# A change to a kernel

A Trainium2 kernel in raw Bass. Each change is traced through the code before it is run; then its result is given, and at the end why.

## The inputs

The reference program's inputs, by name, type and shape:

~~~text
x: float32 [8, 1024, 128]
adj: int32 [8, 1024, 1024]
L0_gnn_W: float32 [256, 128]
L0_gnn_b: float32 [128]
L1_gnn_Wqkv: float32 [384, 128]
L1_gnn_bqkv: float32 [384]
L1_gnn_Wo: float32 [128, 128]
L1_gnn_bo: float32 [128]
L1_gnn_ln1_g: float32 [128]
L1_gnn_ln1_b: float32 [128]
L1_gnn_W1: float32 [512, 128]
L1_gnn_b1: float32 [512]
L1_gnn_W2: float32 [128, 512]
L1_gnn_b2: float32 [128]
L1_gnn_ln2_g: float32 [128]
L1_gnn_ln2_b: float32 [128]
~~~

## The kernel

This version passes the check below. Parts that the changes do not touch are left out, as marked.

~~~python
import concourse.bass as bass
from concourse import mybir
from contextlib import ExitStack
fp32 = mybir.dt.float32
bf16 = mybir.dt.bfloat16
fp16 = mybir.dt.float16
i32 = mybir.dt.int32
ALU = mybir.AluOpType
ACT = mybir.ActivationFunctionType
AX = mybir.AxisListType
B, N, C = 8, 1024, 128
P = 128
T = N // P
HALF = N // 2
TH = T // 2
S = 25
LW = 32
DEST, COUNT = 25, 26
HEADS, D = 8, 16
DFF = 4 * C
FC = DFF // P
# ... lines 22 to 24 left out
GROUP = 4
SPAN = P // GROUP
VW = D + 1
# ... lines 28 to 31 left out
CW = N // CHUNKS
MAGIC = float(0x5F3759DF)
# ... lines 34 to 47 stand in the diff
    def __init__(self, eng, sem):
        self.eng, self.sem, self.n = eng, sem, 0
    def step(self, ins):
        ins.then_inc(self.sem, 1)
        self.n += 1
    def settle(self):
        self.eng.wait_ge(self.sem, self.n)
    def link(self, ins):
        self.step(ins)
        self.settle()
def program(nc, x, adj, L0_W, L0_b, Wqkv, bqkv, Wo, bo, ln1_g, ln1_b, W1, b1, W2, b2, ln2_g, ln2_b, out):
    h_rows = nc.dram_tensor("h_rows", [B * (N + 1), C], fp32).ap()
    lists = [nc.dram_tensor("neighbour_lists%d" % k, [N, LW], i32).ap() for k in range(2)]
    pooled = [nc.dram_tensor("pooled_rows%d" % k, [N, C], fp32).ap() for k in range(2)]
    ctx = ExitStack()
    with ctx:
        def sb(name, shape, dt=fp32):
            return ctx.enter_context(nc.sbuf_tensor(name, shape, dt))
        def sem(name):
            return ctx.enter_context(nc.semaphore(name))
        identf = sb("identf", [P, P])
        identb = sb("identb", [P, P], bf16)
# ... lines 70 to 90 stand in the diff
        adj_t = sb("adj_t", [P, 2, N], i32)
        adj_m = sb("adj_m", [P, N], i32)
        keys = sb("keys", [P, T, N], fp16)
# ... lines 94 to 123 left out
        h2T = sb("h2T", [P, N])
# ... lines 125 to 127 left out
        q_near = sb("q_near", [P, 2, HALF])
        q_far = sb("q_far", [P, 2, 2, HALF])
        k_g0 = sb("k_g0", [P, N])
        k_g1 = sb("k_g1", [P, 2, N])
        va = sb("va", [P, 2, GROUP, T, VW])
        v_rows = sb("v_rows", [P, HEADS, T, VW])
        m1 = sb("m1", [P, T, N], bf16)
        barred = sb("barred", [P, T, N], bf16)
        probs = sb("probs", [P, 2, GROUP, HALF])
# ... lines 137 to 155 stand in the diff
        s_setup = sem("setup")
        s_setup_dve = sem("setup_dve")
        s_w_in = sem("w_in")
        s_wT_ready = sem("wT_ready")
# ... lines 160 to 165 stand in the diff
        s_adj_in1 = sem("adj_in1")
        s_adj_used = sem("adj_used")
# ... lines 168 to 182 left out
        s_more = [[sem("more%d_%d" % (f, t)) for t in range(T)] for f in range(B)]
# ... lines 184 to 198 left out
        s_v_sb = sem("v_sb")
        s_va_in0 = sem("va_in0")
# ... lines 201 to 206 stand in the diff
        s_gscores = sem("gscores")
        s_gmax = sem("gmax")
# ... lines 209 to 233 left out
        s_out_ready = sem("out_ready")
        s_out_stored = sem("out_stored")
# ... lines 236 to 242 stand in the diff
            return t.rearrange("(t p) c -> p t c", p=P)
        def graph(t, g):
            return rows_of(t[g, :, :])
        def table(g):
            return h_rows[g * (N + 1):g * (N + 1) + N, :]
        def keys_of(g, f, kt):
            cols = slice(kt * P, (kt + 1) * P)
# ... lines 250 to 261 stand in the diff
                spans.append(nba[:, i % 2, lo:min(hi, NA), :])
            if hi > NA:
                spans.append(nbb[:, max(lo, NA) - NA:hi - NA, :])
            return spans
        with nc.Block() as block:
            @block.sync
            def _(sp):
                def load_weights():
                    sp.dma_start(w_l0[:, :, :], L0_W.rearrange("(a p) o -> p a o", p=P)).then_inc(s_w_in, 16)
                    for j in range(3):
                        sp.dma_start(wstage[:, j * C:(j + 1) * C], Wqkv[j * C:(j + 1) * C, :]).then_inc(s_w_in, 16)
                    sp.dma_start(wstage[:, 3 * C:4 * C], Wo[:, :]).then_inc(s_w_in, 16)
                    for j in range(FC):
                        sp.dma_start(wstage[:, (4 + j) * C:(5 + j) * C], W1[j * C:(j + 1) * C, :]).then_inc(s_w_in, 16)
# ... lines 276 to 282 stand in the diff
                    for a in range(2):
# ... lines 284 to 294 stand in the diff
                    if i >= 2:
                        sp.wait_ge(s_adj_used, i - 1)
                    sp.dma_start(adj_t[:, t % 2, :], adj[l, t * P:(t + 1) * P, :]).then_inc(ADJ[t % 2], 16)
                def load_shift(g, qh):
                    sp.wait_ge(s_nflag, g + 1)
                    wide = sp.value_load(nflag_i[0:1, g % 2:g % 2 + 1], min_val=0, max_val=1)
                    with sp.If(wide > 0):
# ... lines 302 to 308 stand in the diff
                def turn_values(f, hg):
                    sp.wait_ge(s_v_sb, 2 * f + 2)
                    if f:
                        sp.wait_ge(s_pv, STEPS * f - (0 if hg else T))
                    for a in range(GROUP):
                        at = a * SPAN
                        h = hg * GROUP + a
                        sp.dma_start(va[0:P - at, hg, a, :, :], v_rows[at:P, h, :, :]).then_inc(VA[hg], 16)
                        if a:
                            sp.dma_start(va[P - at:P, hg, a, :, :], v_rows[0:at, h, :, :]).then_inc(VA[hg], 16)
# ... lines 319 to 374 left out
                sp.wait_ge(s_out_stored, 32 * B)
            @block.gpsimd
            def _(pool):
                pool.memset(identf[:, :], 0.0)
                pool.memset(identb[:, :], 0.0)
                pool.memset(negident[:, :], 0.0)
# ... lines 381 to 406 stand in the diff
                    pool.dma_start(lsorted[:, k, :, :], rows_of(lists[k])).then_inc(s_lists_in, 16)
                def scatter_lists(r):
# ... lines 409 to 466 left out
            def _(dve):
# ... lines 468 to 475 left out
                def inverse_roots(mv, w, tiles=(0, T)):
# ... lines 477 to 490 left out
                    ch.step(nc.vector.tensor_scalar(w[:, 4, :], w[:, 2, :], -1.0, None, ALU.mult))
                    return nc.vector.tensor_tensor(w[:, 3, :], mv[:, :, 0], w[:, 2, :], ALU.mult)
                def setup():
                    nc.vector.memset(lst[:, :, :], 0)
                    nc.vector.memset(cb[:, :], 0.0).then_inc(s_setup_dve, 1)
                    dve.wait_ge(s_setup, 2)
                    nc.vector.tensor_copy(prio[:, :], adj_m[:, :])
                    nc.vector.tensor_copy(level[:, :], level_i[:, :]).then_inc(s_setup_dve, 1)
                    dve.wait_ge(s_setup_dve, 2)
# ... lines 500 to 506 stand in the diff
                    ch.link(nc.vector.tensor_copy(stage_part[:, 1, :, :], stage_rows))
                    ch.link(nc.vector.tensor_copy(bias_t[32:33, :, :], stage_part[32:33, 1, :, :]))
                    ch.link(nc.vector.tensor_tensor(bias_t[64:65, :, :], stage_rows[64:65, :, :], stage_part[64:65, 1, :, :], ALU.subtract))
                    ch.link(nc.vector.tensor_scalar(diag1[:, :], identf[:, :], g1c[:, 0:1], None, ALU.mult))
                    dve.wait_ge(s_b1_ready, 1)
                    nc.vector.tensor_tensor(b1c[:, :], b1c[:, :], m[:, 0, 0:FC], ALU.add).then_inc(s_bias_ready, 1)
                def list_tile(l, t):
                    dve.wait_ge(ADJ[t % 2], 16 * (TH * l + t // 2 + 1))
                    nc.vector.scalar_tensor_tensor(out=keys[:, t, :], in0=adj_t[:, t % 2, :], scalar=0.0, in1=prio[:, :],
                                                   op0=ALU.not_equal, op1=ALU.mult).then_inc(s_adj_used, 1)
# ... lines 517 to 535 left out
                def find_crowded():
                    eighth = cand[:, :, :].rearrange("p t (c k) -> p t c k", k=8)[:, :, :, 7]
                    ch.link(nc.vector.tensor_reduce(full[:, 1:1 + T], eighth, AX.X, ALU.max))
                    nc.vector.tensor_reduce(full[:, 0:1], full[:, 1:1 + T], AX.X, ALU.max).then_inc(s_full_ready, 1)
                def crowded_tiles(r):
# ... lines 541 to 544 left out
                    with dve.If(again > 0):
                        for t in range(T):
                            key = keys[:, t, :]
                            for k in range(4):
                                v = vals[:, t, 8 * k:8 * k + 8]
                                at = 8 * T * r + 8 * t + 2 * k
# ... lines 551 to 577 left out
                def pool_tile(f, t):
# ... lines 579 to 589 left out
                    def further(level):
                        lo, hi = BASE[t], CUTS[t][level]
                        at = ch.n
# ... lines 593 to 611 left out
                    at = ch.n
                    with dve.If(n > BASE[t]):
                        further(0)
                    with dve.Else():
                        dve.sem_inc(s_chain, ch.n - at)
                    ch.settle()
                    dve.sem_inc(s_pooled, 1)
                def context(g, u):
                    qh, hg = divmod(u, 2)
# ... lines 621 to 625 left out
                    nc.vector.tensor_tensor(o, c[:, :, :, 0:D], rd, ALU.mult).then_inc(s_ctxn, 1)
                def residual(p):
                    for h in range(2):
                        dve.wait_ge(s_proj_ready, 2 * p + h + 1)
                        k = slice(h * TH, (h + 1) * TH)
                        nc.vector.scalar_tensor_tensor(out=y[:, k, :], in0=h2[:, p % 2, k, :], scalar=0.0,
                                                       in1=m[:, h, :].rearrange("p (t c) -> p t c", t=TH), op0=ALU.max, op1=ALU.add).then_inc(s_y_ready, 1)
                    dve.wait_ge(s_y_ready, 2 * p + 2)
                    moments(lambda t: y[:, t, :], st3, mv3)
                    ch.link(inverse_roots(mv3, nw3))
                    for t in range(T):
                        nc.vector.tensor_scalar(y[:, t, :], y[:, t, :], nw3[:, 4, t:t + 1], nw3[:, 3, t:t + 1], ALU.mult, ALU.add).then_inc(s_n_ready, 1)
                def finish(p, h):
                    tiles = (h * TH, (h + 1) * TH)
                    k = slice(*tiles)
                    def ffn(t):
                        return m[:, h, t % TH * C:(t % TH + 1) * C]
# ... lines 643 to 649 stand in the diff
                        nc.vector.tensor_scalar(y2[:, t, :], ffn(t), nw4[:, 4, t:t + 1], nw4[:, 3, t:t + 1], ALU.mult, ALU.add).then_inc(s_ffn_used, 1)
                    dve.wait_ge(s_ffn_used, T * p + (h + 1) * TH)
                    ch.link(nc.vector.tensor_tensor(y2[:, k, :], y2[:, k, :], rows[:, G2:G2 + 1, :].to_broadcast([P, TH, C]), ALU.mult))
                    dve.wait_ge(s_x1b, p + 1)
                    nc.vector.tensor_tensor(y2[:, k, :], y2[:, k, :], x1[:, p % 2, k, :], ALU.add).then_inc(s_out_ready, 1)
                def linear(f):
                    dve.wait_ge(s_x1_in, 32 * (f + 1))
                    for h in range(2):
                        dve.wait_ge(s_lin_ready, 2 * f + h + 1)
                        v = x1[:, f % 2, h * TH:(h + 1) * TH, :]
                        nc.vector.scalar_tensor_tensor(out=v, in0=m[:, h, :].rearrange("p (t c) -> p t c", t=TH), scalar=0.0, in1=v,
                                                       op0=ALU.max, op1=ALU.add).then_inc(s_lin_used, 1)
                    dve.wait_ge(s_lin_used, 2 * f + 2)
                    moments(lambda t: x1[:, f % 2, t, :], st2, mv2)
                    ch.link(inverse_roots(mv2, nw2))
                    for h in range(2):
# ... lines 666 to 691 stand in the diff
                def wide_maxima(g, qh):
                    dve.wait_ge(s_nflag, g + 1)
                    wide = dve.value_load(nflag_i[0:1, g % 2:g % 2 + 1], min_val=0, max_val=1)
                    count = HEADS * TH
                    at = (2 * g + qh) * count
                    with dve.If(wide > 0):
                        for i in range(count):
                            dve.wait_ge(s_gscores, at + i + 1)
                            nc.vector.tensor_reduce(shift[:, i:i + 1], sc[:, 2 * (i % 2):2 * (i % 2) + 2, :].rearrange("p a n -> p (a n)"),
                                                    AX.X, ALU.max).then_inc(s_gmax, 1)
                        dve.wait_ge(s_gmax, at + count)
                        nc.vector.tensor_scalar(shift[:, :], shift[:, :], -1.0, None, ALU.mult).then_inc(s_gshift, 1)
                        dve.wait_ge(s_gshift_row, 2 * g + qh + 1)
                        nc.vector.tensor_copy(shf[:, :], sc[0:count, 0, 0:P]).then_inc(s_gshift, 1)
# ... lines 706 to 709 left out
                for s in range(-3, B + 1):
# ... lines 711 to 743 left out
                    late = live(f) and not live(g)
# ... lines 745 to 762 left out
                    if live(l) and not late:
                        list_tile(l, 4)
                    if live(r):
# ... lines 766 to 782 stand in the diff
                            list_tile(l, t + 1)
# ... lines 784 to 789 left out
            def _(act):
                def setup():
# ... lines 792 to 799 stand in the diff
                    nc.scalar.activation(stage_w1, sc[:, 1, :], ACT.Copy)
                    nc.scalar.activation(w1T[:, :], sc[:, 1, :], ACT.Copy, scale=g1c[:, 0:1]).then_inc(s_wT_sb, 1)
                    act.wait_ge(s_wT_ready, 3)
                    nc.scalar.activation(w2T[:, :, :], sc[:, 2, :].rearrange("p (c o) -> p c o", c=FC), ACT.Copy).then_inc(s_wT_sb, 1)
                def half_out(dst, bank, ready, n, done, func=ACT.Copy):
                    act.wait_ge(ready, n)
                    nc.scalar.activation(dst, m[:, bank, :], func).then_inc(done, 1)
                def halves_out(dst, g, ready, done, func=ACT.Copy):
                    for h in range(2):
                        half_out(dst[:, h * HALF:(h + 1) * HALF], h, ready, 2 * g + h + 1, done, func)
                def bar(g, kt, bank, half, counts, done):
                    act.wait_ge(counts, T * g + kt + 1)
                    nc.scalar.activation(barred[:, kt, half * HALF:(half + 1) * HALF], m[:, bank, :], ACT.Relu, bias=1.0, scale=-1.0).then_inc(done, 1)
                def exps(g, n):
                    i = STEPS * g + n
                    for pair in range(2):
# ... lines 816 to 818 left out
                        nc.scalar.activation(probs[:, i % 2, 2 * pair:2 * pair + 2, :], sc[:, 2 * pair:2 * pair + 2, :], ACT.Exp, scale=SCALE).then_inc(s_probs, 1)
                def context_out(g, u):
# ... lines 821 to 823 left out
                    nc.scalar.activation(ctx_raw[:, :], cb[:, :], ACT.Copy).then_inc(s_ctx_sb, 1)
# ... lines 825 to 834 left out
                def first_norm(l, t):
                    if t == 0:
                        act.wait_ge(s_rstd1, l + 1)
                    nc.scalar.activation(xh[:, t, :], xh[:, t, :], ACT.Relu, bias=nw1[:, 3, t:t + 1], scale=nw1[:, 4, t:t + 1]).then_inc(s_h_ready, 1)
                def hidden(p, c, bank):
                    half, k = divmod(c, FC)
                    act.wait_ge(s_hid_ready, 2 * FC * p + c + 1)
                    if half and k == 0:
# ... lines 843 to 851 stand in the diff
                        act.wait_ge(s_va_in0, VA_LOADS * f)
                        act.wait_ge(s_va_in1, VA_LOADS * f)
                    nc.scalar.activation(v_rows[:, :, h * TH:(h + 1) * TH, 0:D].rearrange("p g t d -> p t g d"),
                                         m[:, h, :].rearrange("p (t g d) -> p t g d", t=TH, d=D), ACT.Copy).then_inc(s_v_sb, 1)
# ... lines 856 to 858 left out
                for s in range(-3, B + 1):
                    g, p, f, r, l = s, s - 1, s + 1, s + 2, s + 3
                    for n in range(STEPS):
# ... lines 862 to 882 left out
                        if live(f):
                            if n in (18, 19):
                                h = n - 18
                                half_out(hT[:, h * HALF:(h + 1) * HALF], 0, s_hT_ready, 2 * f + h + 1, s_hT_sb)
                            for kt, bank in NEAR_AT.get(n, ()):
# ... lines 888 to 890 left out
                            if n == 25:
                                if p >= 0:
                                    act.wait_ge(s_out_stored, 32 * (p + 1))
                                halves_out(h2T, f, s_h2T_ready, s_h2T_sb, ACT.Relu)
# ... lines 895 to 902 stand in the diff
                def refill(bank):
                    if freed[bank]:
                        pe.wait_ge(*freed[bank])
                def bias_rows(bank, j):
                    nc.tensor.matmul(m[:, bank, :], onesb[:, :], bias_t[:, j:j + 1, :].to_broadcast([P, TH, C]), start=True, stop=False)
                def transposes(bank, src, done):
                    refill(bank)
                    for t in range(TH):
                        last = nc.tensor.transpose(m[:, bank, t * C:(t + 1) * C], src[:, t, :], identf[:, :])
                    last.then_inc(done, 1)
                def setup():
                    pe.wait_ge(s_w_in, W_LOADS)
                    pe.wait_ge(s_setup, 3)
                    for g in range(3):
                        for j in range(4):
                            k = 4 * g + j
                            last = nc.tensor.transpose(sc[:, g, j * C:(j + 1) * C], wstage[:, k * C:(k + 1) * C], identf[:, :])
                        last.then_inc(s_wT_ready, 1)
                    pe.wait_ge(s_wT_sb, 3)
                    for c in range(FC):
# ... lines 923 to 928 stand in the diff
                    o = m[:, bank, :]
                    nc.tensor.matmul(o, identb[:, :], m1[:, kt, half * HALF:(half + 1) * HALF], start=True, stop=False)
                    if kt // TH == half:
                        a = kt % TH * P
                        nc.tensor.matmul(o[:, a:a + P], identb[:, :], identb[:, :], start=False, stop=False)
                    for j in range(TH):
                        last = nc.tensor.matmul(o[:, j * P:(j + 1) * P], m1[:, half * TH + j, kt * P:(kt + 1) * P], identb[:, :],
                                                start=False, stop=(j == TH - 1))
                    last.then_inc(counts, 1)
                def rank_counts(r):
                    pe.wait_ge(s_rank_in, r + 1)
                    refill(2)
                    for t in range(T):
# ... lines 942 to 945 left out
                        last = nc.tensor.matmul(o, before[:, :], onehot[:, t, :], start=False, stop=True)
                    last.then_inc(s_rank_counts, 1)
                    freed[2] = (s_ranks, 2 * (r + 1))
                def wide_scores(g, qh, hint):
# ... lines 950 to 957 left out
                    with nc.body("calm_%d_%d" % (g, qh), valid_engines=[mybir.EngineType.PE]):
                        pe.sem_inc(s_gscores, HEADS * TH)
# ... lines 960 to 962 left out
                def wide_pass(g, qh):
                    count = HEADS * TH
                    at = (2 * g + qh) * count
                    pe.wait_ge(s_far_ready if qh else s_near_ready, T * (g + 1))
                    for i in range(count):
# ... lines 968 to 972 left out
                        for kt in range(T):
                            o = sc[:, 2 * (i % 2) + kt // TH, kt % TH * P:(kt % TH + 1) * P]
                            nc.tensor.matmul(o, q[a:a + SPAN, tq * P:(tq + 1) * P], keys_of(h // GROUP, g, kt)[a:a + SPAN, :], start=True, stop=False)
                            cols = slice(qh * HALF + tq * P, qh * HALF + (tq + 1) * P)
                            for c in range(GROUP):
                                b = (c + h) % GROUP
                                last = nc.tensor.matmul(o[:, c * SPAN:(c + 1) * SPAN], barred[:, kt, cols], negident[:, b * SPAN:(b + 1) * SPAN],
# ... lines 980 to 985 left out
                def scores(g, n):
                    i = STEPS * g + n
                    u, kt = divmod(n, T)
                    qh, hg = divmod(u, 2)
# ... lines 990 to 1001 left out
                    for a in range(GROUP):
                        for c in range(GROUP):
                            b = slice((c + a) % GROUP * SPAN, ((c + a) % GROUP + 1) * SPAN)
                            last = nc.tensor.matmul(sc[c * SPAN:(c + 1) * SPAN, a, :], negident[b, b], barred[b, kt, qh * HALF:(qh + 1) * HALF],
# ... lines 1006 to 1008 left out
                def contexts(i):
# ... lines 1010 to 1018 left out
                    for a in range(GROUP):
                        last = nc.tensor.matmul(cb[a * SPAN:a * SPAN + VW, :], va[:, u % 2, a, kt, :], probs[:, i % 2, a, :],
                                                start=(kt == 0), stop=(kt == T - 1))
                    last.then_inc(s_pv, 1)
                def context_rows(g, u):
                    pe.wait_ge(s_ctx_sb, UNITS * g + u + 1)
                    refill(2)
                    for t in range(TH):
                        last = nc.tensor.transpose(m[:, 2, t * P:(t + 1) * P], ctx_raw[:, t * P:(t + 1) * P], identf[:, :])
                    last.then_inc(s_ctx_rows, 1)
                    freed[2] = (s_ctxn, UNITS * g + u + 1)
                def project(p, h):
# ... lines 1031 to 1033 left out
                    for t in range(TH):
                        cols = slice((h * TH + t) * P, (h * TH + t + 1) * P)
                        last = nc.tensor.matmul(m[:, h, t * C:(t + 1) * C], turned[:, cols], woT[:, :], start=False, stop=(t == TH - 1))
                    last.then_inc(s_proj_ready, 1)
                    freed[h] = (s_y_ready, 2 * p + h + 1)
                def hidden(p, c, bank):
                    half, k = divmod(c, FC)
                    pe.wait_ge(s_nT_sb, 2 * p + half + 1)
                    refill(bank)
                    nc.tensor.matmul(m[:, bank, :], w1T[:, k * P:(k + 1) * P], turned[:, half * HALF:(half + 1) * HALF], start=True, stop=True).then_inc(s_hid_ready, 1)
                    freed[bank] = (s_hid_sb, 2 * FC * p + c + 1)
                def forward(p, half, part):
# ... lines 1046 to 1048 left out
                    pe.wait_ge(s_hid_sb, 2 * FC * p + (half + 1) * FC)
                    for t in range(2 * part, 2 * part + 2):
                        o = m[:, half, t * C:(t + 1) * C]
                        cols = slice((half * TH + t) * P, (half * TH + t + 1) * P)
                        nc.tensor.matmul(o, turned[:, cols], diag1[:, :], start=False, stop=False)
                        for k in range(FC):
                            last = nc.tensor.matmul(o, hid[:, k, t * P:(t + 1) * P], w2T[:, k, :], start=False, stop=(t == TH - 1 and k == FC - 1))
                    if part:
                        last.then_inc(s_ffn_ready, 1)
                    freed[half] = (s_ffn_used, T * p + (half + 1) * TH)
                def linear(f, h):
# ... lines 1060 to 1063 left out
                    for t in range(TH):
                        cols = slice((h * TH + t) * P, (h * TH + t + 1) * P)
                        o = m[:, h, t * C:(t + 1) * C]
                        nc.tensor.matmul(o, hT[:, cols], w_l0[:, 0, :], start=False, stop=False)
                        last = nc.tensor.matmul(o, aT[:, cols], w_l0[:, 1, :], start=False, stop=(t == TH - 1))
                    last.then_inc(s_lin_ready, 1)
                    freed[h] = (s_lin_used, 2 * f + h + 1)
# ... lines 1071 to 1100 stand in the diff
                    for n in range(STEPS):
                        i = STEPS * g + n
# ... lines 1103 to 1118 left out
                        if live(p):
# ... lines 1120 to 1126 left out
                            if n == 8:
                                for h in range(2):
                                    pe.wait_ge(s_n_ready, T * p + (h + 1) * TH)
                                    transposes(h, y[:, h * TH:(h + 1) * TH, :], s_nT_ready)
                                    freed[h] = (s_nT_sb, 2 * p + h + 1)
                            for c, bank in HID_AT.get(n, ()):
# ... lines 1133 to 1138 stand in the diff
                                refill(2)
                                nc.tensor.transpose(m[0:1, 2, 0:P], full[:, 0:1], identf[:, :]).then_inc(s_full_rows, 1)
                                freed[2] = (s_rank_in, r + 1)
                            if n == 7:
                                rank_counts(r)
                        if live(f):
# ... lines 1145 to 1152 left out
                            if n == 20:
                                pe.wait_ge(s_ag_in, 16 * (f + 1))
                                for h in range(2):
                                    transposes(h, ag[:, h * TH:(h + 1) * TH, :], s_aT_ready)
                                    freed[h] = (s_aT_sb, 2 * f + h + 1)
                            if n in (21, 22):
                                linear(f, n - 21)
                            if n == 25:
                                for h in range(2):
                                    pe.wait_ge(s_h2_ready, 2 * f + h + 1)
                                    transposes(h, h2[:, f % 2, h * TH:(h + 1) * TH, :], s_h2T_ready)
# ... lines 1164 to 1177 stand in the diff
_OUTS = [((B, N, C), 'float32')]
# ... lines 1179 to 1195 left out
~~~

## The check

Each version is built for the chip and then run in the instruction-level simulator with its race detector on. The run must end, and the outputs must be finite and agree with the reference within bounds. A version can fail by a data race, a semaphore race, a deadlock, NaN or inf, wrong values, a read of memory that it has not written, or a refusal by the build. The simulator fills memory that was never written with NaN and refuses most reads of bytes that still belong to an earlier tile. The race detector takes semaphore waits and drains, with what follows from them, as order. Queue order serves between TensorE's matmuls and transposes, except in the row-tile case below; on another engine it does not order a compute instruction's write after an earlier compute instruction's read, whatever the distance. It also counts as data races, when nothing orders them, two engines on one PSUM bank and 32-partition quadrant, reads included; two matmuls from different row tiles of one tiling mode into one bank and quadrant; and two Pool instructions in which different Q7 cores both read or both write the same 16 partitions, the cores being counted from each operand's start partition. A wait on an engine's compute instruction covers its earlier compute instructions. Most reads of SBUF or PSUM bytes last written under another tensor's name are refused, padding included.

## Change 1, to the kernel above

~~~diff
--- before.py
+++ after.py
@@ -34,14 +34,15 @@
 NA = 13
 BASE = [16, 11, 10, 9, 8, 7, 6, 5]
 CUTS = [[18, 20, S], [12, S], [11, S], [10, S], [9, S], [8, S], [7, S], [6, S]]
-L0B, BO, B12, BV = range(4)
+L0B, BO, B12 = range(3)
 G2, B2R = range(2)
-PROJECTIONS = [(0, 0, 0), (1, 0, 0), (1, 0, 1), (0, 1, 0), (1, 1, 0), (1, 1, 1), (0, 0, 1), (0, 1, 1)]
+PROJECTIONS = [(0, 0), (1, 0), (1, 1), (0, 1)]
 FAR_AT = {0: [(0, 0), (1, 1)], 1: [(2, 0)], 2: [(3, 1), (4, 0)], 4: [(5, 1)], 5: [(6, 2)], 6: [(7, 2)]}
 NEAR_AT = {17: [(0, 2), (1, 0)], 20: [(2, 2)], 21: [(3, 2)], 23: [(4, 2)], 24: [(5, 2), (6, 0)], 25: [(7, 2)]}
 HID_AT = {9: [(0, 0), (1, 1)], 10: [(2, 0), (3, 1)], 13: [(4, 1), (5, 2)], 14: [(6, 1), (7, 2)]}
 FFN_AT = {11: (0, 0), 12: (0, 1), 15: (1, 0), 16: (1, 1)}
-PROJ_AT = {26: [(0, 0), (1, 1)], 27: [(2, 0), (3, 1)], 28: [(4, 2), (5, 0)], 29: [(6, 1), (7, 2)]}
+PROJ_AT = {26: (0, 0), 27: (1, 1), 28: (2, 0), 29: (3, 1)}
+PROJ_BANK = dict(PROJ_AT.values())
 MASK_AT = {7: 0, 9: 1, 11: 2, 13: 3, 15: 4, 17: 5, 19: 6, 21: 7}
 AGGS = 4
 class Chain:
@@ -70,21 +71,24 @@
         negident = sb("negident", [P, P], bf16)
         before = sb("before", [P, P], bf16)
         onesb = sb("onesb", [P, P], bf16)
-        head_sum = sb("head_sum", [P, GROUP])
+        head_sum = sb("head_sum", [P, GROUP, 2])
+        packed = sb("packed_rows", [P, 2])
         prio = sb("prio", [P, N], fp16)
         node_i = sb("node_i", [P, T], i32)
         level_i = sb("level_i", [P, COUNT], i32)
         level = sb("level", [P, COUNT])
         w_l0 = sb("w_l0", [P, 2, C])
-        wqk = sb("wqk", [P, 2, 2, P])
+        wqk = sb("wqk", [P, 2, P])
         wv = sb("wv", [P, C])
         woT = sb("woT", [P, C])
         w1T = sb("w1T", [P, DFF])
         w2T = sb("w2T", [P, FC, C])
         diag1 = sb("diag1", [P, C])
-        bias_t = sb("bias_tiles", [P, 4, C], bf16)
+        bias_t = sb("bias_tiles", [P, 3, C], bf16)
         rows = sb("bias_rows", [P, 2, C])
         bqk = sb("bqk", [P, 2, 2])
+        bqk_abs = sb("bqk_abs", [P, 2, 2])
+        bvc = sb("bvc", [P, 1])
         b1c = sb("b1c", [P, FC])
         g1c = sb("g1c", [P, 2])
         xh = sb("xh", [P, T, C])
@@ -137,19 +141,20 @@
         ctx_raw = sb("ctx_raw", [P, HALF])
         rden = sb("rden", [P, TH, GROUP])
         ctxn = sb("ctxn", [P, T, C])
-        amax = sb("amax", [P, 2, 2, 2])
-        pmax = sb("pmax", [P, 2, 2])
-        prod = sb("prod", [P, 2])
+        amax = sb("amax", [P, 2, 2])
+        pmax = sb("pmax", [P, 2])
+        prod = sb("prod", [P, 1])
         nflag = sb("nflag", [2, 1])
         nflag_i = sb("nflag_i", [2, 2], i32)
         shift = sb("shift", [P, HEADS * TH])
         shf = sb("shf", [HEADS * TH, P])
         wstage = probs[:, :, :, :].rearrange("p j a n -> p (j a n)")
         stage_w1 = wstage[:, 2048:2560]
-        stage_rows = wstage[:, 2560:3072].rearrange("p (j c) -> p j c", j=4)
+        stage_rows = wstage[:, 2560:2944].rearrange("p (j c) -> p j c", j=3)
+        bv_wide = wstage[:, 2944:3072]
         stage_b2 = wstage[:, 3072:3200]
         zero_rows = wstage[0:B, 3712:3840]
-        stage_part = wstage[:, 3200:3712].bitcast(bf16).rearrange("p (k j c) -> p k j c", k=2, j=4)
+        stage_part = wstage[:, 3200:3584].bitcast(bf16).rearrange("p (k j c) -> p k j c", k=2, j=3)
         sc = ctx.enter_context(nc.psum_tensor("sc", [P, 4, HALF], fp32))
         cb = ctx.enter_context(nc.psum_tensor("cb", [P, HALF], fp32))
         m = ctx.enter_context(nc.psum_tensor("m", [P, 3, HALF], fp32))
@@ -160,6 +165,8 @@
         s_wT_sb = sem("wT_sb")
         s_b1_ready = sem("b1_ready")
         s_bias_ready = sem("bias_ready")
+        s_bv_wide = sem("bv_wide")
+        s_bv_ready = sem("bv_ready")
         s_zero_out = sem("zero_out")
         s_chain = sem("dve_chain")
         s_adj_in0 = sem("adj_in0")
@@ -201,6 +208,7 @@
         s_va_in1 = sem("va_in1")
         s_qk_ready = sem("qk_ready")
         s_qk_sb = sem("qk_sb")
+        s_largest = sem("largest")
         s_prod_ready = sem("prod_ready")
         s_flag_row = sem("flag_row")
         s_nflag = sem("nflag")
@@ -236,7 +244,7 @@
         ADJ = [s_adj_in0, s_adj_in1]
         VA = [s_va_in0, s_va_in1]
         VA_LOADS = 16 * (2 * GROUP - 1)
-        W_LOADS = 16 * (1 + 3 + 1 + FC + 1 + 2 + 5 + 2 * 2 * GROUP + FC + 2)
+        W_LOADS = 16 * (1 + 3 + 1 + FC + 1 + 2 + 4 + 2 * 2 * GROUP + FC + 2 + 1)
         def live(g):
             return 0 <= g < B
         def rows_of(t):
@@ -250,12 +258,13 @@
             return k_g1[:, f % 2, cols] if g else k_g0[:, cols]
         def queries_of(g, f, qh):
             return q_far[:, f % 2, g, :] if qh else q_near[:, g, :]
-        def projected(j, f):
-            a, g, h = PROJECTIONS[j]
+        def projected(a, g, h, f):
             if a == 0:
                 return queries_of(g, f, h)
             cols = slice(h * HALF, (h + 1) * HALF)
             return k_g1[:, f % 2, cols] if g else k_g0[:, cols]
+        def first_row(h):
+            return h % GROUP * SPAN + h // GROUP * D
         def slots_of(t, i, lo, hi):
             spans = []
             if lo < NA:
@@ -276,7 +285,7 @@
                     sp.dma_start(wstage[:, 8 * C:12 * C], W2[:, :]).then_inc(s_w_in, 16)
                     for j, v in ((G2, ln2_g), (B2R, ln2_b)):
                         sp.dma_start(rows[:, j, :], v.rearrange("(a n) -> a n", a=1).to_broadcast([P, C])).then_inc(s_w_in, 16)
-                    for j, v in ((L0B, L0_b), (BO, bo), (B12, ln1_b), (BV, bqkv[2 * C:3 * C])):
+                    for j, v in ((L0B, L0_b), (BO, bo), (B12, ln1_b)):
                         sp.dma_start(stage_rows[:, j, :], v.rearrange("(a n) -> a n", a=1).to_broadcast([P, C])).then_inc(s_w_in, 16)
                     sp.dma_start(stage_b2, b2.rearrange("(a n) -> a n", a=1).to_broadcast([P, C])).then_inc(s_w_in, 16)
                     sp.wait_ge(s_setup, 3)
@@ -284,11 +293,13 @@
                         for g in range(2):
                             for h in range(GROUP):
                                 at = a * C + (g * GROUP + h) * D
-                                sp.dma_start(bqk[h * SPAN:h * SPAN + D, a, g:g + 1], bqkv[at:at + D].rearrange("(p a) -> p a", a=1)).then_inc(s_w_in, 16)
+                                row = first_row(g * GROUP + h)
+                                sp.dma_start(bqk[row:row + D, a, g:g + 1], bqkv[at:at + D].rearrange("(p a) -> p a", a=1)).then_inc(s_w_in, 16)
                     for j in range(FC):
                         sp.dma_start(b1c[:, j:j + 1], b1[j * C:(j + 1) * C].rearrange("(p a) -> p a", a=1)).then_inc(s_w_in, 16)
                     for j, v in ((0, ln1_g), (1, ln1_b)):
                         sp.dma_start(g1c[:, j:j + 1], v.rearrange("(p a) -> p a", a=1)).then_inc(s_w_in, 16)
+                    sp.dma_start(bvc[:, :], bqkv[2 * C:3 * C].rearrange("(p a) -> p a", a=1)).then_inc(s_w_in, 16)
                     sp.dma_start(h_rows.rearrange("(b n) c -> b n c", b=B)[:, N, :], zero_rows).then_inc(s_zero_out, 16)
                 def load_list_tile(l, t):
                     i = l * T + t
@@ -302,7 +313,7 @@
                         sp.wait_ge(s_gshift, 4 * g + 2 * qh + 2)
                         for h in range(HEADS):
                             q = queries_of(h // GROUP, g, qh)
-                            at = h % GROUP * SPAN + D
+                            at = h % GROUP * SPAN + (D - first_row(h) % SPAN)
                             sp.dma_start(q[at:at + 1, :], shf[h * TH:(h + 1) * TH, :]).then_inc(s_shift_in, 16)
                     with sp.Else():
                         sp.sem_inc(s_shift_in, 16 * HEADS)
@@ -381,26 +392,25 @@
                 pool.memset(onesb[:, :], 1.0)
                 pool.memset(before[:, :], 1.0)
                 pool.memset(zero_rows, 0.0)
-                pool.memset(head_sum[:, :], 1.0).then_inc(s_setup, 1)
+                pool.memset(head_sum[:, :, :], 1.0).then_inc(s_setup, 1)
                 pool.wait_ge(s_setup, 1)
                 for mat, v in ((identf, 1.0), (identb, 1.0), (negident, MASKED)):
                     pool.affine_select(out=mat[:, :], in_=mat[:, :], compare_op=ALU.not_equal, fill=v, base=0,
                                        pattern=[[-1, P]], channel_multiplier=1)
                 pool.affine_select(out=before[:, :], in_=before[:, :], compare_op=ALU.is_gt, fill=0.0, base=0,
                                    pattern=[[1, P]], channel_multiplier=-1)
-                pool.affine_select(out=head_sum[:, :], in_=head_sum[:, :], compare_op=ALU.is_ge, fill=0.0, base=0,
-                                   pattern=[[-SPAN, GROUP]], channel_multiplier=1)
+                pool.affine_select(out=head_sum[:, :, :], in_=head_sum[:, :, :], compare_op=ALU.is_ge, fill=0.0, base=0,
+                                   pattern=[[-SPAN, GROUP], [-D, 2]], channel_multiplier=1)
                 pool.iota(adj_m[:, :], pattern=[[-1, N]], base=N, channel_multiplier=0)
                 pool.iota(node_i[:, :], pattern=[[P, T]], base=0, channel_multiplier=1)
                 pool.iota(level_i[:, :], pattern=[[1, COUNT]], base=0, channel_multiplier=0).then_inc(s_setup, 1)
                 pool.wait_ge(s_setup, 2)
-                pool.affine_select(out=head_sum[:, :], in_=head_sum[:, :], compare_op=ALU.is_ge, fill=0.0, base=SPAN - 1,
-                                   pattern=[[SPAN, GROUP]], channel_multiplier=-1)
+                pool.affine_select(out=head_sum[:, :, :], in_=head_sum[:, :, :], compare_op=ALU.is_ge, fill=0.0, base=D - 1,
+                                   pattern=[[SPAN, GROUP], [D, 2]], channel_multiplier=-1)
                 pool.memset(bqk[:, 0, :], 0.0)
                 pool.memset(bqk[:, 1, :], 1.0)
                 pool.memset(bias_t[:, :, :], 0.0)
-                pool.memset(v_rows[:, :, :, :], 1.0)
-                pool.memset(wqk[:, :, :, :], 0.0).then_inc(s_setup, 1)
+                pool.memset(v_rows[:, :, :, :], 1.0).then_inc(s_setup, 1)
                 def load_lists(r):
                     pool.wait_ge(s_lists_out, 16 * T * (r + 1))
                     k = r % 2
@@ -500,7 +510,15 @@
                 def bias_tiles():
                     dve.wait_ge(s_w_in, W_LOADS)
                     dve.wait_ge(s_setup, 3)
+                    nc.vector.tensor_scalar(bv_wide, identf[:, :], 0.0, bvc[:, 0:1], ALU.mult, ALU.add).then_inc(s_bv_wide, 1)
                     ch.link(nc.vector.tensor_tensor(stage_rows[:, B12, :], stage_rows[:, B12, :], stage_b2, ALU.add))
+                    ch.link(nc.vector.tensor_reduce(packed[:, :], head_sum[:, :, :].rearrange("p h g -> p g h"), AX.X, ALU.add))
+                    rows_in = packed[:, :].rearrange("p (a g) -> p a g", a=1).to_broadcast([P, 2, 2])
+                    ch.link(nc.vector.tensor_tensor(bqk_abs[:, :, :], bqk[:, :, :], rows_in, ALU.mult))
+                    ch.link(nc.vector.tensor_reduce(pmax[:, :], bqk_abs[:, :, :], AX.X, ALU.max, apply_absolute_value=True))
+                    ch.link(nc.vector.tensor_copy(bqk_abs[:, :, 0], pmax[:, :]))
+                    dve.wait_ge(s_bv_ready, 1)
+                    ch.link(nc.vector.tensor_tensor(stage_rows[:, BO, :], stage_rows[:, BO, :], m[:, 1, 0:C], ALU.add))
                     ch.link(nc.vector.tensor_copy(stage_part[:, 0, :, :], stage_rows))
                     ch.link(nc.vector.tensor_copy(bias_t[0:1, :, :], stage_part[0:1, 0, :, :]))
                     ch.link(nc.vector.tensor_tensor(stage_rows, stage_rows, stage_part[:, 0, :, :], ALU.subtract))
@@ -643,7 +661,7 @@
                     dve.wait_ge(s_ffn_ready, 2 * p + h + 1)
                     moments(ffn, st4, mv4, tiles)
                     ch.link(inverse_roots(mv4, nw4, tiles))
-                    dve.wait_ge(s_qk_ready, 8 * min(p + 2, B))
+                    dve.wait_ge(s_qk_ready, 4 * min(p + 2, B))
                     if p:
                         dve.wait_ge(s_out_stored, 32 * p)
                     for t in range(*tiles):
@@ -666,26 +684,16 @@
                         for t in range(h * TH, (h + 1) * TH):
                             last = nc.vector.tensor_scalar(h2[:, f % 2, t, :], x1[:, f % 2, t, :], nw2[:, 4, t:t + 1], nw2[:, 3, t:t + 1], ALU.mult, ALU.add)
                         last.then_inc(s_h2_ready, 1)
-                def largest(f):
-                    def amax_of(j, a, g, v):
-                        ch.step(nc.vector.tensor_reduce(amax[:, a, g, j:j + 1], v, AX.X, ALU.max, apply_absolute_value=True))
-                    dve.wait_ge(s_qk_sb, 8 * f + 3)
-                    amax_of(0, 0, 0, q_near[:, 0, :])
-                    amax_of(0, 1, 0, k_g0[:, 0:HALF])
-                    amax_of(1, 1, 0, k_g0[:, HALF:N])
-                    dve.wait_ge(s_qk_sb, 8 * f + 6)
-                    amax_of(0, 0, 1, q_near[:, 1, :])
-                    amax_of(0, 1, 1, k_g1[:, f % 2, 0:HALF])
-                    amax_of(1, 1, 1, k_g1[:, f % 2, HALF:N])
-                def largest_rest(f):
-                    def amax_of(j, a, g, v):
-                        ch.step(nc.vector.tensor_reduce(amax[:, a, g, j:j + 1], v, AX.X, ALU.max, apply_absolute_value=True))
-                    dve.wait_ge(s_qk_sb, 8 * f + 8)
-                    amax_of(1, 0, 0, q_far[:, f % 2, 0, :])
-                    amax_of(1, 0, 1, q_far[:, f % 2, 1, :])
-                    ch.settle()
-                    ch.link(nc.vector.tensor_reduce(pmax[:, :, :], amax[:, :, :, :], AX.X, ALU.max))
-                    nc.vector.tensor_tensor(prod[:, :], pmax[:, 0, :], pmax[:, 1, :], ALU.mult).then_inc(s_prod_ready, 1)
+                def largest(f, j):
+                    a, h = PROJECTIONS[j]
+                    dve.wait_ge(s_qk_sb, 8 * f + 2 * j + 2)
+                    nc.vector.tensor_reduce(amax[:, a, h:h + 1], m[:, PROJ_BANK[j], :], AX.X, ALU.max, apply_absolute_value=True).then_inc(s_largest, 1)
+                def products(f):
+                    dve.wait_ge(s_largest, 4 * f + 4)
+                    ch.link(nc.vector.tensor_reduce(pmax[:, :], amax[:, :, :], AX.X, ALU.max))
+                    ch.link(nc.vector.tensor_tensor(pmax[:, :], pmax[:, :], bqk_abs[:, :, 0], ALU.add))
+                    nc.vector.tensor_tensor(prod[:, :], pmax[:, 0:1], pmax[:, 1:2], ALU.mult).then_inc(s_prod_ready, 1)
+                def flag(f):
                     dve.wait_ge(s_flag_row, f + 1)
                     ch.link(nc.vector.tensor_reduce(nflag[0:1, :], m[0:1, 2, 0:HEADS], AX.X, ALU.max))
                     nc.vector.tensor_scalar(nflag_i[0:1, f % 2:f % 2 + 1], nflag[0:1, :], SAFE, None, ALU.is_gt).then_inc(s_nflag, 1)
@@ -766,17 +774,25 @@
                         pool_tile(r, 1)
                     if live(g):
                         context(g, 2)
+                    if live(f):
+                        largest(f, 0)
                     if live(l) and not late:
                         list_tile(l, 5)
+                    if live(f):
+                        largest(f, 1)
+                    if live(l) and not late:
                         merge_pair(4)
                     if live(f):
-                        largest(f)
+                        largest(f, 2)
                     if live(l) and not late:
                         list_tile(l, 6)
+                    if live(f):
+                        largest(f, 3)
+                        products(f)
                     if live(r):
                         pool_tile(r, 2)
                     if live(f):
-                        largest_rest(f)
+                        flag(f)
                     if live(l) and late:
                         for t in range(2, T - 2, 2):
                             list_tile(l, t)
@@ -792,8 +808,8 @@
                     act.wait_ge(s_setup, 3)
                     for a in range(2):
                         act.wait_ge(s_wT_ready, 1)
-                        nc.scalar.activation(wqk[:, a, :, :].rearrange("p g (h w) -> p (g h) w", h=GROUP)[:, :, 0:D],
-                                             sc[:, 0, a * C:(a + 1) * C].rearrange("p (h d) -> p h d", d=D), ACT.Copy)
+                        nc.scalar.activation(wqk[:, a, :].rearrange("p (h g d) -> p g h d", g=2, d=D),
+                                             sc[:, 0, a * C:(a + 1) * C].rearrange("p (g h d) -> p g h d", g=2, d=D), ACT.Copy)
                     nc.scalar.activation(wv[:, :], sc[:, 0, 2 * C:3 * C], ACT.Copy)
                     nc.scalar.activation(woT[:, :], sc[:, 0, 3 * C:4 * C], ACT.Copy).then_inc(s_wT_sb, 1)
                     act.wait_ge(s_wT_ready, 2)
@@ -843,9 +859,10 @@
                         act.wait_ge(s_ffn_ready, 2 * p + 1)
                     nc.scalar.activation(hid[:, k, :], m[:, bank, :], ACT.Relu, bias=b1c[:, k:k + 1]).then_inc(s_hid_sb, 1)
                 def projection(f, j, bank):
-                    a, hg, _h = PROJECTIONS[j]
-                    act.wait_ge(s_qk_ready, 8 * f + j + 1)
-                    nc.scalar.activation(projected(j, f), m[:, bank, :], ACT.Identity, bias=bqk[:, a, hg:hg + 1]).then_inc(s_qk_sb, 1)
+                    a, h = PROJECTIONS[j]
+                    act.wait_ge(s_qk_ready, 4 * f + j + 1)
+                    for g in range(2):
+                        nc.scalar.activation(projected(a, g, h, f), m[:, bank, :], ACT.Identity, bias=bqk[:, a, g:g + 1], scale=packed[:, g:g + 1]).then_inc(s_qk_sb, 1)
                 def value_rows(f, h):
                     act.wait_ge(s_v_ready, 2 * f + h + 1)
                     if f and h == 0:
@@ -895,8 +912,8 @@
                             if n == 30:
                                 value_rows(f, 0)
                                 value_rows(f, 1)
-                            for j, bank in PROJ_AT.get(n, ()):
-                                projection(f, j, bank)
+                            if n in PROJ_AT:
+                                projection(f, *PROJ_AT[n])
             @block.tensor
             def _(pe):
                 freed = [None, None, None]
@@ -923,6 +940,10 @@
                         last = nc.tensor.matmul(m[:, 0, c:c + 1], stage_w1[:, c * P:(c + 1) * P], g1c[:, 1:2], start=True, stop=True)
                     last.then_inc(s_b1_ready, 1)
                     freed[0] = (s_bias_ready, 1)
+                def value_bias():
+                    pe.wait_ge(s_bv_wide, 1)
+                    nc.tensor.matmul(m[:, 1, 0:C], bv_wide, woT[:, :], start=True, stop=True).then_inc(s_bv_ready, 1)
+                    freed[1] = (s_bias_ready, 1)
                 def count_edges(f, kt, bank, half, counts):
                     pe.wait_ge(s_m1_ready, T * f + (T if half else max(kt + 1, TH)))
                     refill(bank)
@@ -1071,30 +1092,29 @@
                 def value_rows(f):
                     for h in range(2):
                         refill(h)
-                        bias_rows(h, BV)
                         pe.wait_ge(s_h2T_sb, 2 * f + h + 1)
                         for t in range(TH):
                             cols = slice((h * TH + t) * P, (h * TH + t + 1) * P)
-                            last = nc.tensor.matmul(m[:, h, t * C:(t + 1) * C], h2T[:, cols], wv[:, :], start=False, stop=(t == TH - 1))
+                            last = nc.tensor.matmul(m[:, h, t * C:(t + 1) * C], h2T[:, cols], wv[:, :], start=True, stop=True)
                         last.then_inc(s_v_ready, 1)
                         freed[h] = (s_v_sb, 2 * f + h + 1)
                 def projection(f, j, bank):
-                    a, hg, h = PROJECTIONS[j]
+                    a, h = PROJECTIONS[j]
                     refill(bank)
                     half = h2T[:, h * HALF:(h + 1) * HALF]
                     if a == 0:
-                        nc.tensor.matmul(m[:, bank, :], wqk[:, a, hg, :], half, start=True, stop=True).then_inc(s_qk_ready, 1)
+                        nc.tensor.matmul(m[:, bank, :], wqk[:, a, :], half, start=True, stop=True).then_inc(s_qk_ready, 1)
                     else:
                         tiles = half.rearrange("p (t n) -> p t n", t=TH)
                         for c in range(GROUP):
                             b = slice(c * SPAN, (c + 1) * SPAN)
                             o = m[b, bank, :].rearrange("p (t n) -> p t n", t=TH)
                             at = c * SPAN
-                            last = nc.tensor.matmul(o[:, :, 0:P - at], wqk[:, a, hg, b], tiles[:, :, at:P], start=True, stop=True)
+                            last = nc.tensor.matmul(o[:, :, 0:P - at], wqk[:, a, b], tiles[:, :, at:P], start=True, stop=True)
                             if c:
-                                last = nc.tensor.matmul(o[:, :, P - at:P], wqk[:, a, hg, b], tiles[:, :, 0:at], start=True, stop=True)
+                                last = nc.tensor.matmul(o[:, :, P - at:P], wqk[:, a, b], tiles[:, :, 0:at], start=True, stop=True)
                         last.then_inc(s_qk_ready, 1)
-                    freed[bank] = (s_qk_sb, 8 * f + j + 1)
+                    freed[bank] = (s_largest, 4 * f + j + 1)
                 setup()
                 for s in range(-3, B + 1):
                     g, p, f, r, l = s, s - 1, s + 1, s + 2, s + 3
@@ -1133,6 +1153,8 @@
                                 hidden(p, c, bank)
                             if n in FFN_AT:
                                 forward(p, *FFN_AT[n])
+                        if s == -2 and n == 8:
+                            value_bias()
                         if live(r):
                             if n == 3:
                                 pe.wait_ge(s_full_ready, r + 1)
@@ -1164,14 +1186,12 @@
                                     freed[h] = (s_h2T_sb, 2 * f + h + 1)
                             if n == 30:
                                 value_rows(f)
-                            for j, bank in PROJ_AT.get(n, ()):
-                                projection(f, j, bank)
+                            if n in PROJ_AT:
+                                projection(f, *PROJ_AT[n])
                             if n == 31:
                                 pe.wait_ge(s_prod_ready, f + 1)
                                 refill(2)
-                                for hg in range(2):
-                                    last = nc.tensor.matmul(m[0:1, 2, hg * GROUP:(hg + 1) * GROUP], prod[:, hg:hg + 1], head_sum[:, :], start=True, stop=True)
-                                last.then_inc(s_flag_row, 1)
+                                nc.tensor.matmul(m[0:1, 2, 0:HEADS], prod[:, 0:1], head_sum[:, :, :].rearrange("p h g -> p (h g)"), start=True, stop=True).then_inc(s_flag_row, 1)
                                 freed[2] = (s_nflag, f + 1)
 _INS = ['x', 'adj', 'L0_gnn_W', 'L0_gnn_b', 'L1_gnn_Wqkv', 'L1_gnn_bqkv', 'L1_gnn_Wo', 'L1_gnn_bo', 'L1_gnn_ln1_g', 'L1_gnn_ln1_b',
         'L1_gnn_W1', 'L1_gnn_b1', 'L1_gnn_W2', 'L1_gnn_b2', 'L1_gnn_ln2_g', 'L1_gnn_ln2_b']
~~~

### Trace

1. The diff, hunk by hunk.
- Constants: `BV` goes, `PROJECTIONS` falls from 8 to 4, `PROJ_AT` holds one projection per step 26 to 29, and `PROJ_BANK` is new.
- Buffers: `head_sum` [P,4,2], `packed`, `wqk` [P,2,P], `bias_t` with 3 rows, `bqk_abs`, `bvc`, smaller `amax`/`pmax`/`prod`, and a re-cut `wstage` with `bv_wide`.
- Semaphores: `s_bv_wide`, `s_bv_ready`, `s_largest`; `W_LOADS` changes.
- SP: `bqk` rows at `first_row`, a `bvc` load, a new shift row.
- Pool: two-group `head_sum`; the `wqk` memset is removed.
- DVE: `bias_tiles` grows, `finish` waits for 4 per graph, `largest`/`flag` read PSUM.
- ACT: packed weights; two activations per projection.
- PE: `value_bias`, values without bias, 4 projections, one flag matmul.

2. Loads and staging. The count is 1+3+1+FC+1+2, then three rows plus b2 = 4, then 16 `bqk` loads, FC, 2, and 1 for `bvc`; this equals the new `W_LOADS`. Columns are `stage_rows` 2560:2944, `bv_wide` 2944:3072, b2 3072:3200, and `stage_part` 3200:3584, which is 768 bf16 = 2*3*128. `zero_rows` starts at 3712. Nothing overlaps.

3. Packed weights. Could a `wqk` column stay unwritten without the memset? The destination `(h g d)` covers 4*2*16 = 128 columns. All are written, and head h of group g starts at h*32+g*16. `first_row(g*4+h)` gives the same number.

4. `head_sum`. The two selects keep p-32h-16g in 0..15. For p=20, h=0, only g=1 survives. Reducing over h leaves `packed[20]` = (0,1). The second select follows `pool.wait_ge(s_setup, 2)`, which covers the first.

5. Scores. ACT writes `m*packed + bqk`. For group 1, rows 0..15 of each span get q=0 and k=1, because `bqk[:, 1, :]` is preset to 1.0 and `bqk[:, 0, :]` to 0. Could the shift land in a live row? For group 0 it is at row 16, for group 1 at row 16-16=0; both lie in the dead half, with k equal to 1. The other dead rows contribute 0*1.

6. Is `packed` ordered before ACT uses it as a scale? DVE writes it before `s_bias_ready`. PE's `freed[0]` and `freed[1]` both carry `(s_bias_ready, 1)`, so PE passes that value before its first refill of bank 0 or 1. ACT's projection waits on `s_qk_ready`, raised later by PE. The order follows.

7. `value_bias`. `bv_wide` is `identf*0 + bvc`, so column j holds bv. The matmul yields sum_p bv[p]*woT[p,c] in every partition of bank 1. Adding this to `BO` replaces adding bv to v, because each context is divided by its own weight sum. PE has waited `s_wT_sb` 3 in setup. DVE reads after `s_bv_ready`, with one PSUM input. The next bank 1 writer waits `s_bias_ready`. `bv_wide` shares storage with `probs`, first overwritten by `Exp` at s=0, after PE scores issued later than this matmul.

8. Can `bias_tiles` block PE before PE reaches s=-2, n=8? On its way PE needs `s_full_ready` 1 at n=3 and `s_rank_in` 1 at n=7. If `bias_tiles` preceded `find_crowded` on DVE there would be a cycle. The call site is in left-out lines. The printed lines show no such order, so this stays an open exposure.

9. `bias_tiles` internals. `packed`, `bqk_abs`, `pmax` and the copy into `bqk_abs[:, :, 0]` are each linked, so each read follows its write's completion. `bqk_abs` masks the preset 1.0 rows by `packed`, and the maximum over g leaves the row's own |bias|.

10. Projection banks. j=0..3 use banks 0,1,0,1. For f=0: PE raises `s_qk_ready` to 1, ACT reads twice (`s_qk_sb` 2), DVE reads after 2 and raises `s_largest` to 1, and PE's j=2 waits for 1. For j=3, ACT reaches 8, DVE raises 4, and `value_rows` waits for 3 and 4. For f=7 the ends are 32, 64 and 32. Do ACT and DVE share a bank at once? DVE waits for the second activation, so no. The PSUM rule of the Trainium skill, that two engines must not meet in a bank and quadrant, is kept.

11. New PE dependence on DVE. At n=28 PE needs `largest(f, 0)`, which DVE runs after `context(g, 2)`; at n=30 it needs `largest(f, 3)`, after `list_tile(l, 6)`. Could `context_rows(g, 2)` be issued after n=28? Unit 2 ends with step 23; the issuing line is left out. Could SP load tile 6 only after `turn_values(f, ...)`, which needs `s_v_sb`? SP's order is left out too. `load_list_tile` itself needs only earlier tiles used. Nothing printed closes a cycle.

12. Single-buffered outputs. `q_near` is read through n=15 and `k_g0` through n=23 of graph g. ACT overwrites them after matmuls of n=26 to 28. The Trainium skill states that matmuls complete in program order, so those reads are done. `k_g1` and `q_far` alternate by `f % 2`. The first six ACT increments still cover both near queries and all keys; the total is still 8.

13. Flag. `amax` is read by a linked reduce before the next graph writes it. `pmax` and `prod` are protected because `flag` waits `s_flag_row`, raised after PE read `prod`. The bound max|Wx| + |b| is at least the true maximum, so it can only choose the wide path more often. The flag matmul writes 8 columns, h-major, and a maximum ignores their order.

14. Values. Four `start=True` matmuls write disjoint columns of a bank. The Trainium skill says `first_mm` clears bits, not data, so earlier columns survive; nothing accumulates. With `wv` and `h2T` waited for as before, the removed `bias_rows` carried no wait. `finish` waits for 4*(p+2) where each graph now gives 4; this is already met in the preceding stage. Every projection column is written, since `0:P-at` and `P-at:P` partition each tile.

15. Weighing. Values, counts and bank ownership close. The riskiest new access is DVE's read of `m[:, PROJ_BANK[j], :]`, closed by `dve.wait_ge(s_qk_sb, 8 * f + 2 * j + 2)` and `freed[bank] = (s_largest, 4 * f + j + 1)`. The remaining exposure is a hang from steps 8 and 11, resting on left-out placements. A pass is the forecast.

Verdict before the run: it passes the check (chance of passing: 76 in 100).

### Result

The version passed the check.

## Why change 1 passed

A near version failed with a data race:

~~~text
PsumBankConflict: PSUM bank conflict (core 0): DVE READ(m) and the earlier Activation READ(m) both use PSUM bank 5, partitions 0-31, and nothing orders them: the earlier instruction is Activation instruction #64 and engine DVE is only synchronized with Activation instructions through #61.
Prior Instruction I-17077 : ACT Activation out=[dt.float32@q_near_set+512:[[1024, 128], [1, 512]]] in=[dt.float32@m_set:[[1536, 128], [1, 512]], dt.float32@bqk_set+1:[[4, 128], [1, 1]], dt.float32@packed_rows_set+1:[[2, 128], [1, 1]], 0] func=ActivationFunctionType.Identity  update:S[qk_sb]++1
[cut]
~~~

From that version to this one:

~~~diff
--- before.py
+++ after.py
@@ -687,5 +687,5 @@
                 def largest(f, j):
                     a, h = PROJECTIONS[j]
-                    dve.wait_ge(s_qk_ready, 4 * f + j + 1)
+                    dve.wait_ge(s_qk_sb, 8 * f + 2 * j + 2)
                     nc.vector.tensor_reduce(amax[:, a, h:h + 1], m[:, PROJ_BANK[j], :], AX.X, ALU.max, apply_absolute_value=True).then_inc(s_largest, 1)
                 def products(f):
@@ -918,11 +918,7 @@
             def _(pe):
                 freed = [None, None, None]
-                scanned = [0, 0, 0]
                 def refill(bank):
                     if freed[bank]:
                         pe.wait_ge(*freed[bank])
-                    if scanned[bank]:
-                        pe.wait_ge(s_largest, scanned[bank])
-                        scanned[bank] = 0
                 def bias_rows(bank, j):
                     nc.tensor.matmul(m[:, bank, :], onesb[:, :], bias_t[:, j:j + 1, :].to_broadcast([P, TH, C]), start=True, stop=False)
@@ -1119,6 +1115,5 @@
                                 last = nc.tensor.matmul(o[:, :, P - at:P], wqk[:, a, b], tiles[:, :, 0:at], start=True, stop=True)
                         last.then_inc(s_qk_ready, 1)
-                    freed[bank] = (s_qk_sb, 8 * f + 2 * j + 2)
-                    scanned[bank] = 4 * f + j + 1
+                    freed[bank] = (s_largest, 4 * f + j + 1)
                 setup()
                 for s in range(-3, B + 1):
~~~

The risky place is a PSUM bank with two readers. After each projection, ACT reads `m[:, bank, :]` twice, once per group, and DVE's `largest` now reduces the same bank instead of the SBUF copies.

In the passing version, `dve.wait_ge(s_qk_sb, 8 * f + 2 * j + 2)` makes DVE wait for both activations. For f=0, j=0 that value is 2. `freed[bank] = (s_largest, 4 * f + j + 1)` then holds PE's next use of the bank until DVE's reduce is done, which by then also covers ACT's reads.

The near version had `dve.wait_ge(s_qk_ready, 4 * f + j + 1)`, the same semaphore value that ACT's `projection` waits for, so matmul completion released both readers. Its message names a DVE read and an ACT read of PSUM bank 5, which is `m` bank 0 (`sc` and `cb` fill banks 0 to 4). The ACT instruction writes `q_near` at +512 with bias `bqk`+1, so it is the group 1 copy of a j=0 projection. The DVE instruction is cut; it is likely the `largest` reduce for j=0.

The deciding rule, that two engines may not share a bank and quadrant unordered, reads included, comes from the check and the message. The Trainium skill's page on PSUM says the same of trn2. The chip was not run.

The trace in hindsight. Step 10 decided it: its counts of 2, 8 and 4 for f=0, and 32, 64 and 32 for f=7, recount correctly, and it asked directly whether ACT and DVE meet in one bank. Step 8 (where `bias_tiles` is called relative to `find_crowded`) and step 11 (the issue point of `context_rows` and SP's order) rested on left-out lines and were marked so; the pass settles both for the simulator, since no hang occurred.

To carry over. When a change makes a second engine read a PSUM bank that another engine already reads, check that it waits for the first reader's last completion, not merely for the matmul, and that the bank's next writer waits for the later reader.
